# A change to a kernel

A Trainium2 kernel in raw Bass. Each change is traced through the code before it is run; then its result is given, and at the end why.

## The inputs

From the reference program:

~~~python
kernel_name = 'mk_pixart_seq_d4_seqx_r4_d05e4d'
~~~

The reference program's inputs, by name, type and shape:

~~~text
x: float32 [2, 1024, 256]
ctx_1024: float32 [2, 64, 256]
cond_1024: float32 [2, 256]
L0_xcond_Wq: float32 [256, 256]
L0_xcond_bq: float32 [256]
L0_xcond_Wkv: float32 [256, 512]
L0_xcond_bkv: float32 [512]
L0_xcond_Wp: float32 [256, 256]
L0_xcond_bp: float32 [256]
L0_xcond_Wss_q: float32 [256, 512]
L0_xcond_bss_q: float32 [512]
L0_xcond_Wss_kv: float32 [256, 512]
L0_xcond_bss_kv: float32 [512]
L1_xcond_ln_gamma: float32 [256]
L1_xcond_ln_beta: float32 [256]
L1_xcond_Wq: float32 [256, 256]
L1_xcond_Wk: float32 [256, 256]
L1_xcond_Wv: float32 [256, 256]
L1_xcond_router_W: float32 [768, 3]
L1_xcond_router_b: float32 [3]
L1_xcond_e_w1: float32 [3, 768, 512]
L1_xcond_e_b1: float32 [3, 512]
L1_xcond_e_w2: float32 [3, 512, 256]
L1_xcond_e_b2: float32 [3, 256]
L1_xcond_gate_w1: float32 [768, 256]
L1_xcond_gate_b1: float32 [256]
L1_xcond_gate_w2: float32 [256, 256]
L1_xcond_gate_b2: float32 [256]
L1_xcond_out_w: float32 [256, 256]
L1_xcond_out_b: float32 [256]
L2_xcond_W_mod: float32 [256, 1536]
L2_xcond_b_mod: float32 [1536]
L2_xcond_W_qkv: float32 [256, 768]
L2_xcond_b_qkv: float32 [768]
L2_xcond_W_proj: float32 [256, 256]
L2_xcond_b_proj: float32 [256]
L2_xcond_W_qc: float32 [256, 256]
L2_xcond_b_qc: float32 [256]
L2_xcond_W_kvc: float32 [256, 512]
L2_xcond_b_kvc: float32 [512]
L2_xcond_W_cproj: float32 [256, 256]
L2_xcond_b_cproj: float32 [256]
L2_xcond_W_mlp1: float32 [256, 1024]
L2_xcond_b_mlp1: float32 [1024]
L2_xcond_W_mlp2: float32 [1024, 256]
L2_xcond_b_mlp2: float32 [256]
L3_xcond_w_ada: float32 [256, 2304]
L3_xcond_b_ada: float32 [2304]
L3_xcond_w_qkv: float32 [256, 768]
L3_xcond_b_qkv: float32 [768]
L3_xcond_w_so: float32 [256, 256]
L3_xcond_b_so: float32 [256]
L3_xcond_w_q: float32 [256, 256]
L3_xcond_b_q: float32 [256]
L3_xcond_w_kv: float32 [256, 512]
L3_xcond_b_kv: float32 [512]
L3_xcond_w_co: float32 [256, 256]
L3_xcond_b_co: float32 [256]
L3_xcond_w_m1: float32 [256, 2048]
L3_xcond_b_m1: float32 [2048]
L3_xcond_w_m2: float32 [1024, 256]
L3_xcond_b_m2: float32 [256]
~~~

## The kernel

This version passes the check below. Parts that the changes do not touch are left out, as marked.

~~~python
from contextlib import ExitStack
import numpy as np
import concourse.bass as bass
import concourse.mybir as mybir
F32 = mybir.dt.float32
F32R = mybir.dt.float32r
ALU = mybir.AluOpType
ACT = mybir.ActivationFunctionType
X = mybir.AxisListType.X
P = 128
D = 256
KC = D // P
B = 2
L = 1024
T = L // P
NB = 2
TB = T // NB
BLK = TB * P
H = 16
HD = D // H
# ... lines 21 to 23 left out
E = 3
RH = 512
MC = E * RH // P
# ... lines 27 to 30 left out
QK_SCALE = float(HD) ** -0.5
# ... lines 32 to 44 left out
C_BQ2, C_BK2, C_BQC, C_BKC, C_BCP, C_BM1 = 76, 78, 80, 82, 84, 86
C_BQ3, C_BK3, C_BQ3C, C_BK3C, C_BM13 = 94, 96, 98, 100, 102
C_COND = 118
# ... lines 48 to 60 stand in the diff
        base = (nc.sbuf_base + 63) // 64 * 64
        top = [base]
        def at(name, shape, dt, offset):
            return nc.alloc_sbuf_tensor_at(name, shape, dt, offset=offset)
        def keep(name, shape, dt=F32):
            size = int(np.prod(shape[1:])) * 4
            o = top[0]
            top[0] = o + (size + 31) // 32 * 32
            return at(name, shape, dt, o)
        def region(size):
            o = top[0]
            top[0] += size
            return o
        def sem(name):
            return es.enter_context(nc.semaphore(name))
        ident = keep("ident", [P, P])
# ... lines 77 to 84 stand in the diff
        vb2 = keep("vb2", [P, D])
        vb3 = keep("vb3", [P, D])
        rb = keep("rb", [P, E])
        colT = keep("colT", [P, N_COL])
        mod2 = keep("mod2", [P, B, N_MC])
# ... lines 90 to 93 left out
        vw2 = keep("vw2", [P, B, N_VW])
        rc2 = keep("rc2", [P, B, E])
        mod = keep("mod", [P, N_MC])
        v_ctx = keep("v_ctx", [P, 3, HC, 32])
        kw = keep("kw", [P, KC, S + E])
# ... lines 99 to 105 stand in the diff
        mv = keep("mv", [P, NB, TB, 2])
# ... lines 107 to 114 stand in the diff
        rm = keep("rm", [P, NB, TB])
        RA = region(40 * 1024 + 64)
        RC1 = region(34 * 1024)
        RC2 = region(24 * 1024)
        RF = region(48 * 1024)
        assert top[0] <= nc.sbuf_usable_end, (top[0], nc.sbuf_usable_end)
        K1 = 1024
# ... lines 122 to 170 left out
        gT = at("gT", [P, NB, KC, BLK], F32, RC2 + 12 * K1)
        g1 = [at("g1_0", [P, KC, BLK], F32, RC2 + 20 * K1), at("g1_1", [P, KC, BLK], F32, RF + 44 * K1)]
        p1 = at("p1", [P, NB, TB, 2, S], F32, RF + 24 * K1)
        pT = at("pT", [E, NB, BLK], F32, RF + 28 * K1)
        p_bc = at("p_bc", [P, NB, E, BLK], F32, RF + 32 * K1)
# ... lines 176 to 188 stand in the diff
        gelu = at("gelu", [P, 4, BLK], F32, RA + 32 * K1)
        gelus = [at("gelu_hi", [P, 4, BLK], F32R, RF + 16 * K1), at("gelu_lo", [P, 4, BLK], F32R, RF + 40 * K1)]
        gate3 = [at("gate3_0", [P, 4, BLK], F32, RA), at("gate3_1", [P, 4, BLK], F32, RF + 16 * K1)]
        up3 = [at("up3_0", [P, 4, BLK], F32, RA + 8 * K1), at("up3_1", [P, 4, BLK], F32, RF + 24 * K1)]
        taken = at("taken", [P, 2, H * S], F32, RA + 16 * K1)
# ... lines 194 to 196 left out
        ps = es.enter_context(nc.psum_tensor("ps", [P, 8, 512], F32))
        consts_ld, ident_ld, rows_ld, ctx_ld = sem("consts_ld"), sem("ident_ld"), sem("rows_ld"), sem("ctx_ld")
        s_mod_ld, s_kv_ld, s_l1_ld, rc1_ld = sem("s_mod_ld"), sem("s_kv_ld"), sem("s_l1_ld"), sem("rc1_ld")
        ra_ld, rc2_ld, out_stored = sem("ra_ld"), sem("rc2_ld"), [sem("out_stored0"), sem("out_stored1")]
        x_ld = [sem("x_ld0"), sem("x_ld1")]
        set_pe, set_act, set_dve, set_pool = sem("set_pe"), sem("set_act"), sem("set_dve"), sem("set_pool")
        mrow_done, mrow_copied = sem("mrow_done"), sem("mrow_copied")
        dve_step, ctx_var, ctx_rstd = sem("dve_step"), sem("ctx_var"), sem("ctx_rstd")
        begun = sem("begun")
        ve_ready, rstd_ready, xhat_ready = sem("ve_ready"), sem("rstd_ready"), sem("xhat_ready")
        ln_turned, hT_ready = sem("ln_turned"), sem("hT_ready")
        q_done, qT_ready = sem("q_done"), sem("qT_ready")
        kblk_ready, s_ready, s_read, p_exp, p_turned, pT_ready = (sem(n) for n in (
            "kblk_ready", "s_ready", "s_read", "p_exp", "p_turned", "pT_ready"))
        ts_ready, ts_read, top_marked, top_sub, top_exp, top_ready, tp_turned, tpT_ready, tpv_done, to_ready, to_turned, toT_ready = (sem(n) for n in (
            "ts_ready", "ts_read", "top_marked", "top_sub", "top_exp", "top_ready", "tp_turned", "tpT_ready", "tpv_done", "to_ready", "to_turned", "toT_ready"))
        pv_done, o_ready, o_turned, oT_ready = sem("pv_done"), sem("o_ready"), sem("o_turned"), sem("oT_ready")
        y_done, yT_ready, y_turned, x_final = sem("y_done"), sem("yT_ready"), sem("y_turned"), sem("x_final")
        p1s_done, p1_sub, p1_exp, p1_ready, p1_turned, p1T_hi, p1T_ready, vw_hi, vw_ready = (sem(n) for n in (
            "p1s_done", "p1_sub", "p1_exp", "p1_ready", "p1_turned", "p1T_hi", "p1T_ready", "vw_hi", "vw_ready"))
        lg_done, lg_sub, lg_exp, lg_ready, lg_turned, pT_made = (sem(n) for n in (
# ... lines 218 to 233 stand in the diff
        wk_ready, ws_ready, ws_read, wp_exp, wp_turned, wpT_ready, wpv_done, wo_ready = (sem(n) for n in (
            "wk_ready", "ws_ready", "ws_read", "wp_exp", "wp_turned", "wpT_ready", "wpv_done", "wo_ready"))
# ... lines 236 to 260 left out
        def _(sp):
            sp.dma_start(s_ctx[:, :], g["ctx_1024"].rearrange("b s d -> (b s) d")).then_inc(ctx_ld, 16)
            sp.dma_start(ident[:, :], g["c_ident"]).then_inc(ident_ld, 16)
# ... lines 264 to 269 left out
            for tile, name, part in ((s_gev, "L1_xcond_gate_w1", 1), (s_gan, "L1_xcond_gate_w1", 2),
                                     (s_rev, "L1_xcond_router_W", 1), (s_ran, "L1_xcond_router_W", 2)):
                sp.dma_start(tile[:, :, :], rows(g[name][part * D:(part + 1) * D, :])).then_inc(s_l1_ld, 16)
# ... lines 273 to 280 stand in the diff
                sp.dma_start(tile[:, :], g[name][a:z].unsqueeze(0).broadcast_to([P, z - a])).then_inc(consts_ld, 16)
            for i, name in enumerate(("L0_xcond_bkv", "L2_xcond_b_kvc", "L3_xcond_b_kv")):
                sp.dma_start(s_vb[:, i, :], g[name][D:2 * D].unsqueeze(0).broadcast_to([P, D])).then_inc(consts_ld, 16)
            sp.dma_start(b2[:, :], g["L1_xcond_e_b2"]).then_inc(consts_ld, 16)
# ... lines 285 to 293 left out
                sp.dma_start(kw[:, :, S:], rows(g["L1_xcond_router_W"][0:D, :])).then_inc(ra_ld, 16)
                sp.dma_start(w2[:, :, :], g["L1_xcond_e_w2"].rearrange("e (k p) n -> p (e k) n", p=P)).then_inc(ra_ld, 16)
# ... lines 296 to 308 stand in the diff
                sp.wait_ge(w32_done, b * NB * NC_HID + NC_HID)
                load_ra()
# ... lines 311 to 317 left out
                sp.dma_start(ob[SHIFT + BLK:L - SHIFT, :].rearrange("(t p) d -> p t d", p=P), x[:, TB:T - 1, :]).then_inc(out_stored[1], 16)
                sp.dma_start(ob[L - SHIFT:L, :], x[0:SHIFT, T - 1, :]).then_inc(out_stored[1], 16)
                sp.dma_start(ob[0:SHIFT, :], x[SHIFT:P, T - 1, :]).then_inc(out_stored[1], 16)
            sp.sem_inc(out_stored[1], 1)
# ... lines 322 to 329 left out
        def _(pe):
# ... lines 331 to 343 left out
            pe.transpose(ps[:, 0, 0:N_COL], s_rows[0:N_COL, :], ident[0:N_COL, 0:N_COL]).then_inc(set_pe, 1)
# ... lines 345 to 426 left out
            with pe.Fori(0, B) as b:
                def ln(i, k, bank=None):
                    pe.wait_ge(xhat_ready, b * 2 * N_LN + 2 * i + k + 1)
                    turn_block(k, xhat, bank).then_inc(ln_turned, 1)
# ... lines 431 to 529 left out
                def add_evidence(k):
# ... lines 531 to 533 left out
                    for t in range(TB):
                        rows, cols = slice(t * P, (t + 1) * P), slice(MC * P + D, MC * P + D + E)
# ... lines 536 to 551 left out
                for k in range(NB):
                    pe.wait_ge(lg_ready, b * NB + k + 1)
                    pe.sem_inc(passed, 1)
# ... lines 555 to 569 left out
                def routed_out(k):
# ... lines 571 to 573 left out
                    ins.then_inc(y_done, 1)
                for k in range(NB):
# ... lines 576 to 578 left out
                    for m in range(MC + 2):
                        n = k * MC + m
                        if m < MC:
# ... lines 582 to 586 left out
                            through_evidence(bank, m, k).then_inc(h1_done, 1)
                        if m >= 2:
# ... lines 589 to 592 left out
                            ins.then_inc(w2_done, 1)
# ... lines 594 to 609 left out
                pe.wait_ge(v_ready, b * NB + 1)
                linear(2, wqk2, KC, hT[:, 0])
# ... lines 612 to 666 stand in the diff
                        for half in range(2):
                            o = 32 * (2 * e + half)
                            ins = pe.matmul(ps[o:o + 32, 7, :], v2[:, kc, VS * (2 * p + e):VS * (2 * p + e) + 32],
# ... lines 670 to 693 stand in the diff
                        if m == NB:
                            pe.wait_ge(v_ready, b * NB + NB)
                        ins = queries_keys(1, qk, 4 + 2 * qk, (k,))
                        if m == 2 * NB - 1:
# ... lines 698 to 727 stand in the diff
                    residual(2, k, False, wproj, (hT_ready, b * (2 * N_LN + 2) + 6 + k + 1), hT)
                for k in range(NB):
# ... lines 730 to 945 left out
        def _(act):
            def affine(dst, src, scale, bias):
                return act.activation(dst, src, ACT.Identity, bias=bias, scale=scale)
# ... lines 949 to 990 left out
            with act.Fori(0, B) as b:
                act.wait_ge(begun, b + 1)
                def ln(i, k, cols, bank=None):
                    bank = 4 * k if bank is None else bank
                    act.wait_ge(ln_turned, b * 2 * N_LN + 2 * i + k + 1)
                    for c in range(KC):
                        if cols is None:
                            ins = act.activation(hT[:, k, c, :], ps[:, bank + c, :], ACT.Copy)
                        else:
                            table, scale, bias = cols
                            ins = affine(hT[:, k, c, :], ps[:, bank + c, :], table[:, scale + c:scale + c + 1], table[:, bias + c:bias + c + 1])
                        if i == 4:
                            ins = affine(hs[:, k, 0, c, :], ps[:, bank + c, :], table[:, scale + c:scale + c + 1], table[:, bias + c:bias + c + 1])
                    ins.then_inc(hT_ready, 1)
# ... lines 1005 to 1014 left out
                def context_attention(i, norm, norm_cols, col, done, scale, bias, next_ln, cols):
# ... lines 1016 to 1033 left out
                    for t in range(T + 2):
# ... lines 1035 to 1040 left out
                        if t == T - 2:
                            act.wait_ge(y_done, b * 12 + done + 1)
                            residual(0, 0, scale, bias)
                    act.wait_ge(y_done, b * 12 + done + 2)
# ... lines 1045 to 1047 left out
                def evidence_exp(k):
                    act.wait_ge(p1_sub, b * NB + k + 1)
                    act.activation(p1[:, k, :, 0, :], p1[:, k, :, 0, :], ACT.Exp, scale=L1_SCALE).then_inc(p1_exp, 1)
                def evidence_turned(k):
                    act.wait_ge(p1_turned, b * NB + k + 1)
                    act.activation(p1T[:, k, :], ps[:, 4 * k, :], ACT.Copy).then_inc(p1T_hi, 1)
# ... lines 1054 to 1058 left out
                for k in range(NB):
                    act.wait_ge(lg_sub, b * NB + k + 1)
                    act.activation(lg[:, k, :, :], lg[:, k, :, :], ACT.Exp).then_inc(lg_exp, 1)
# ... lines 1062 to 1066 left out
                for k in range(NB):
                    act.wait_ge(lg_turned, b * NB + k + 1)
                    act.activation(pT[:, k, :], ps[0:E, 4 * k + 3, :], ACT.Copy).then_inc(pT_made, 1)
# ... lines 1070 to 1080 left out
                def routed(k):
                    act.wait_ge(w2_done, n0 + k * MC + MC)
# ... lines 1083 to 1085 left out
                for n in range(NB * MC):
                    act.wait_ge(h1_done, n0 + n + 1)
                    if n >= 4:
                        act.wait_ge(w2_done, n0 + n - 3)
                    m = n % MC
                    act.activation(ring[:, n % 4, :], ps[:, n % 4, :], ACT.Silu, bias=mod[:, M_HB + m:M_HB + m + 1]).then_inc(h1_act, 1)
                    if n == MC + 1:
                        routed(0)
                    if n == MC + 10:
                        ln(2, 0, (mod, M_SC_A, M_SH_A), 4)
# ... lines 1096 to 1124 stand in the diff
                        act.wait_ge(ring_ready, u0 + turned[p - 2])
# ... lines 1126 to 1159 stand in the diff
                    for c in range(KC):
                        ins = act.activation(hT[:, k, c, :], ps[:, 4 * k + c, :], ACT.Copy)
                    ins.then_inc(hT_ready, 1)
                for k in range(NB):
                    act.wait_ge(y_done, b * 12 + 4 + k + 1)
# ... lines 1165 to 1195 left out
                def window_exp(u):
                    act.wait_ge(ws_read, u0 + u + 1)
                    act.activation(prob[:, u % 2, :], prob[:, u % 2, :], ACT.Exp, scale=QK_SCALE).then_inc(wp_exp, 1)
                def window_copy(u):
# ... lines 1200 to 1202 left out
                    act.activation(wprobT[:, u % 2, :, :], ps[:, 4:6, :].rearrange("p a (j q) -> p (a j) q", q=P), ACT.Copy).then_inc(wpT_ready, 1)
# ... lines 1204 to 1212 left out
                for k in range(NB):
                    act.wait_ge(y_done, b * 12 + 8 + k + 1)
                    residual(k, 6 * k, M3_G_SA, mod[:, M_BG + 4:M_BG + 4 + KC])
                t0 = b * T
                def top_copy(t):
# ... lines 1218 to 1220 left out
                    act.activation(prob3[:, t % 3, :], ps[:, 0:2, :].rearrange("p a n -> p (a n)"), ACT.Copy).then_inc(ts_read, 1)
# ... lines 1222 to 1224 left out
                def turned(t):
# ... lines 1226 to 1295 left out
        def _(dve):
            steps = [0]
            def link(ins):
                steps[0] += 1
                ins.then_inc(dve_step, 1)
                dve.wait_ge(dve_step, steps[0])
# ... lines 1302 to 1304 left out
            dve.tensor_scalar(s_st[:, 8:9], s_st[:, 7:8], EPS5, None, ALU.add)
            dve.tensor_scalar(s_st[:, 9:10], s_st[:, 7:8], EPS6, None, ALU.add).then_inc(ctx_var, 1)
            dve.wait_ge(ctx_rstd, 1)
            for v in range(2):
                dve.tensor_scalar(s_xh[:, v, :], s_ctx[:, :], s_st[:, 6:7], s_st[:, 10 + v:11 + v], ALU.subtract, ALU.mult)
# ... lines 1310 to 1317 stand in the diff
            def plus_biases(first, bank, lot, lots, chunks):
                n = lots * chunks
# ... lines 1320 to 1370 left out
            with dve.Fori(0, B) as b:
                dve.sem_clear(dve_step)
                steps[0] = 0
                def statistics(i, k):
# ... lines 1375 to 1380 left out
                    dve.tensor_scalar(ve[:, k, :], mv[:, k, :, 1], EPS5 if i < 2 else EPS6, None, ALU.add).then_inc(ve_ready, 1)
# ... lines 1382 to 1469 left out
                def evidence_lo(k):
                    dve.wait_ge(p1T_hi, b * NB + k + 1)
                    dve.tensor_tensor(p1lo[:, k, :], ps[0:S, 4 * k, :], p1T[0:S, k, :].bitcast(F32), ALU.subtract).then_inc(p1T_ready, 1)
# ... lines 1473 to 1479 left out
                for k in range(NB):
# ... lines 1481 to 1485 left out
                    dve.tensor_tensor(lg[:, k, :, :], lg[:, k, :, :], rm[:, k, :].unsqueeze(2).broadcast_to([P, TB, E]), ALU.subtract).then_inc(lg_sub, 1)
# ... lines 1487 to 1493 left out
                def gated(k):
                    dve.wait_ge(y_done, b * 12 + 2 + k + 1)
# ... lines 1496 to 1505 left out
                for n in range(NB * MC):
                    dve.wait_ge(h1_act, n0 + n + 1)
                    dve.tensor_tensor(ring[:, n % 4, :], ring[:, n % 4, :], p_bc[:, n // MC, n % MC // 4, :], ALU.mult).then_inc(h1_ready, 1)
# ... lines 1509 to 1523 left out
                uses = [0]
                def place():
                    n = uses[0]
                    uses[0] += 1
                    dve.wait_ge(ring_ready, u0 + n + 1)
                    return ps[:, 2 * (n % 2):2 * (n % 2) + 2, :].rearrange("p a q -> p (a q)")
                def low_parts(qk):
                    dve.wait_ge(hi_ready, b * 2 * KC + qk + 1)
# ... lines 1532 to 1549 stand in the diff
                    for half in range(2):
                        ins = dve.tensor_tensor(xhat[:, half * TB:(half + 1) * TB, 2 * HD * p:2 * HD * (p + 1)].rearrange("p t (e d) -> p t e d", d=HD),
# ... lines 1552 to 1581 stand in the diff
                n0 = b * NB * NC_HID
                def tokens_lo(k):
                    dve.wait_ge(hT_ready, b * (2 * N_LN + 2) + 10 + k + 1)
                    dve.tensor_tensor(hs[:, k, 1, :, :], hT[:, k, :, :], hs[:, k, 0, :, :].bitcast(F32), ALU.subtract).then_inc(hs_lo, 1)
                def hidden_lo(n):
                    dve.wait_ge(h2_ready, n0 + n + 1)
                    dve.tensor_tensor(gelus[1][:, n % 4, :], gelu[:, n % 4, :], gelus[0][:, n % 4, :].bitcast(F32), ALU.subtract).then_inc(h2_lo, 1)
# ... lines 1589 to 1617 left out
                def window_centre(u):
# ... lines 1619 to 1623 left out
                    dve.tensor_tensor(prob[:, u % 2, :].rearrange("p (h s) -> p h s", s=P), sc,
                                      mx[:, u % 2, 0:HC].unsqueeze(2).broadcast_to([P, HC, P]), ALU.subtract).then_inc(ws_read, 1)
# ... lines 1626 to 1687 left out
                def add(k, bank):
# ... lines 1689 to 1745 left out
        def _(pool):
# ... lines 1747 to 1752 left out
            with pool.Fori(0, B) as b:
                def ln(i, blocks=range(NB)):
                    for k in blocks:
                        pool.wait_ge(ve_ready, b * 2 * N_LN + 2 * i + k + 1)
                        pool.tensor_tensor(rstd[:, k, :], ve[:, k, :], minus_half[:, :], ALU.pow).then_inc(rstd_ready, 1)
                ln(0)
                pool.tensor_copy(vw[:, :], vw2[:, b, :]).then_inc(vw_hi, 1)
                pool.wait_ge(vw_hi, b + 1)
# ... lines 1761 to 1769 stand in the diff
                pool.memset(v2[:, :, H * VS:], 0.0)
                pool.memset(v2[:, :, 0:H * VS].rearrange("p t (h d) -> p t h d", d=VS)[:, :, :, HD:VS], 1.0).then_inc(v2_clear, 1)
                for qk in range(2):
                    pool.wait_ge(hi_ready, b * 2 * KC + 2 + qk + 1)
                    pool.tensor_tensor(dense[2 * qk + 1][:, :], full[qk], dense[2 * qk][:, :].bitcast(F32), ALU.subtract).then_inc(lo_ready, 1)
                ln(3)
                pool.wait_ge(pv2_done, b * T * NP + T * NP)
                pool.sem_inc(passed, 1)
                pool.wait_ge(rc1_ld, 9 * 16)
                for i, (parts, w) in enumerate(((w1s, wm1), (w2s, wm2))):
                    pool.tensor_copy(parts[:, 0, :, :], w[:, :, :]).then_inc(w_hi, 1)
                    pool.wait_ge(w_hi, b * 2 + i + 1)
                    pool.tensor_tensor(parts[:, 1, :, :], w[:, :, :], parts[:, 0, :, :].bitcast(F32), ALU.subtract).then_inc(w_split, 1)
# ... lines 1783 to 1785 left out
                pool.sem_inc(passed, 1)
                pairs = v3[:, :, :, :].rearrange("p t (j o) d -> p (t j) o d", o=2)
                pool.memset(pairs[:, :, 0, HD:2 * HD], 0.0)
                pool.memset(pairs[:, :, 1, 0:HD], 0.0).then_inc(v3_clear, 1)
# ... lines 1790 to 1801 left out
                def centre(t):
                    pool.wait_ge(top_marked, t0 + t + 1)
                    sc = prob3[:, t % 3, :].rearrange("p (h s) -> p h s", s=S)
                    pool.tensor_tensor(sc, sc, m8[:, t % 2, :, 0].unsqueeze(2).broadcast_to([P, H, S]), ALU.subtract).then_inc(top_sub, 1)
# ... lines 1806 to 1811 left out
def constants():
    row = np.arange(P)
    head_mask = (row[:, None] // HD == np.arange(HC)).astype(np.float32)
    ones_ctx = (row[:, None] // S == np.arange(64 - 2 * HD)).astype(np.float32)
# ... lines 1816 to 1835 stand in the diff
    arrays = {n: np.ascontiguousarray(np.asarray(a)) for n, a in inputs.items()}
    arrays.update(constants())
# ... lines 1838 to 1845 left out
~~~

## The check

Each version is built for the chip and then run in the instruction-level simulator with its race detector on. The run must end, and the outputs must be finite and agree with the reference within bounds. A version can fail by a data race, a semaphore race, a deadlock, NaN or inf, wrong values, a read of memory that it has not written, or a refusal by the build. The simulator fills memory that was never written with NaN and refuses most reads of bytes that still belong to an earlier tile.

## Change 1, to the kernel above

~~~diff
--- before.py
+++ after.py
@@ -48,13 +48,15 @@
 N_COL = 122
 N_LN, N_Q, N_RES, N_CA = 8, 3, 8, 3
 NP = H // 2
-N_SCORE = 2 + H * T + NP + NP
-N_SPREAD = 2 * NP
-N_RING = N_SCORE + N_SPREAD
+N_RING = 2 + H * T + NP
+N_KEY = 4 * T * NP + NP
+N_SPR = 12 * 16
 UNITS = H * T
 LEAD = 20
 N_RA = 12 * 16
 N_UNIT = T * KC
+def key_entries(p):
+    return 2 * max(0, 2 * T * (p + 1) + 2 - LEAD) + p + 1
 def build(nc, out, g):
     es = ExitStack()
     with es:
@@ -77,8 +79,6 @@
         head_mask = keep("head_mask", [P, HC])
         ones_ctx = keep("ones_ctx", [P, 32])
         ones_win = keep("ones_win", [P, 2, 32])
-        sel = keep("sel", [P, 4, 4, P], F32R)
-        k_aug = keep("k_aug", [P, 1])
         minus_half = keep("minus_half", [P, TB])
         sel3 = keep("sel3", [E, E, P])
         b2 = keep("b2", [E, D])
@@ -99,7 +99,6 @@
         kT = keep("kT", [P, 3, KC, S])
         rc = keep("rc", [P, E])
         x = keep("x", [P, T, D])
-        s_sel = at("s_sel", [P, 4, 4, P], F32, top[0])
         hT = keep("hT", [P, NB, KC, BLK])
         s_st = at("s_st", [P, 16], F32, top[0])
         st = keep("st", [P, NB, TB, 6])
@@ -107,8 +106,9 @@
         ve = keep("ve", [P, NB, TB])
         rstd = keep("rstd", [P, NB, TB])
         mx = keep("mx", [P, 2, H])
-        mm = keep("mm", [P, 2, T])
-        mh = keep("mh", [P, 2, T], F32R)
+        mm = keep("mm", [P, 2, 2, T])
+        mhl = keep("mhl", [P, 2, 2, 2, T], F32R)
+        mxT = keep("mxT", [4 * T, 2, P], F32R)
         fr = keep("fr", [P, 2, TB, 4])
         r1m = keep("r1m", [P, NB, TB])
         lg = keep("lg", [P, NB, TB, E])
@@ -176,13 +176,13 @@
         rT = [at("rT_0", [P, KC, BLK], F32, RF + 44 * K1), at("rT_1", [P, KC, BLK], F32, RC2 + 20 * K1)]
         qx = at("qx", [P, 4, L], F32R, RA)
         kx = at("kx", [P, 4, L], F32R, RA + 16 * K1)
+        rows_of = [at("qx_rows", [P, 4, L], F32, RA), at("kx_rows", [P, 4, L], F32, RA + 16 * K1)]
         dense = [at(n, [P, L], F32R, o) for n, o in (("q_hi", RC2 + 8 * K1), ("q_lo", RA + 32 * K1),
                                                      ("k_hi", RC2), ("k_lo", RC2 + 4 * K1))]
         v2 = at("v2", [P, T, H * VS + HD], F32, RC2 + 12 * K1)
         pt = at("pt", [P, 8, L], F32, RF + 16 * K1)
         full = [hT[:, qk].rearrange("p c q -> p (c q)") for qk in range(2)]
         accS = at("accS", [P, 2, BLK], F32, RF + 8 * K1)
-        mt = at("mt", [P, T, P], F32, RF + 12 * K1)
         w1s = at("w1s", [P, 2, KC, HID], F32R, RA)
         w2s = at("w2s", [P, 2, NC_HID, D], F32R, RA + 16 * K1)
         hs = at("hs", [P, NB, 2, KC, BLK], F32R, RF + 24 * K1)
@@ -218,16 +218,17 @@
             "lg_done", "lg_sub", "lg_exp", "lg_ready", "lg_turned", "pT_made"))
         g1_done, g1_ready, g2_done, gT_ready, pbc_done, pbc_ready = (sem(n) for n in (
             "g1_done", "g1_ready", "g2_done", "gT_ready", "pbc_done", "pbc_ready"))
-        mt_clear, ot_turned, passed = sem("mt_clear"), sem("ot_turned"), sem("passed")
+        ot_turned, passed = sem("ot_turned"), sem("passed")
+        fill_ld, spread_ld, mrow_ld = sem("fill_ld"), [sem(f"spread_ld{i}") for i in range(4)], [sem("mrow_ld0"), sem("mrow_ld1")]
         h1_done, h1_act, h1_ready, w2_done, rT_ready = (sem(n) for n in (
             "h1_done", "h1_act", "h1_ready", "w2_done", "rT_ready"))
         h2_done, h2_ready, w22_done = sem("h2_done"), sem("h2_ready"), sem("w22_done")
         h3_done, h3_read, h3_ready, w32_done = sem("h3_done"), sem("h3_read"), sem("h3_ready"), sem("w32_done")
         v_done, v_ready, v2_clear = sem("v_done"), sem("v_ready"), sem("v2_clear")
-        ring_ready, ring_read, spread_read, hi_ready, lo_ready, full_done, full_ready = (sem(n) for n in (
-            "ring_ready", "ring_read", "spread_read", "hi_ready", "lo_ready", "full_done", "full_ready"))
-        st_ready, pt_ready, pv2_done, acc_read, mt_ready = (sem(n) for n in (
-            "st_ready", "pt_ready", "pv2_done", "acc_read", "mt_ready"))
+        ring_ready, ring_read, hi_ready, lo_ready, full_done, full_ready = (sem(n) for n in (
+            "ring_ready", "ring_read", "hi_ready", "lo_ready", "full_done", "full_ready"))
+        st_ready, st_read, pv2_done, acc_read, mt_ready = (sem(n) for n in (
+            "st_ready", "st_read", "pv2_done", "acc_read", "mt_ready"))
         w_hi, w_split, hs_lo, h2_lo = sem("w_hi"), sem("w_split"), sem("hs_lo"), sem("h2_lo")
         qk3_done, qk3_ready, v3_done, v3_ready, v3_clear = (sem(n) for n in (
             "qk3_done", "qk3_ready", "v3_done", "v3_ready", "v3_clear"))
@@ -273,8 +274,6 @@
             sp.dma_start(head_mask[:, :], g["c_head_mask"]).then_inc(consts_ld, 16)
             sp.dma_start(ones_ctx[:, :], g["c_ones_ctx"]).then_inc(consts_ld, 16)
             sp.dma_start(ones_win[:, :, :], g["c_ones_win"]).then_inc(consts_ld, 16)
-            sp.dma_start(s_sel[:, :, :, :], g["c_sel"]).then_inc(consts_ld, 16)
-            sp.dma_start(k_aug[:, :], g["c_k_aug"]).then_inc(consts_ld, 16)
             sp.dma_start(sel3[:, :, :], g["c_sel3"]).then_inc(consts_ld, 16)
             for tile, name, a, z in ((vb2, "L2_xcond_b_qkv", 2 * D, 3 * D), (vb3, "L3_xcond_b_qkv", 2 * D, 3 * D),
                                      (rb, "L1_xcond_router_b", 0, E)):
@@ -296,13 +295,45 @@
             load_ra()
             def load_x0(b):
                 sp.dma_start(x[:, 0:TB, :], g["x"][b, SHIFT:SHIFT + BLK, :].rearrange("(t p) d -> p t d", p=P)).then_inc(x_ld[0], 16)
+            def spread(b, p):
+                if p == 0:
+                    sp.wait_ge(ring_read, b * N_RING + 2)
+                if p == NP // 2:
+                    sp.wait_ge(lo_ready, b * 2 + 2)
+                if p >= 4:
+                    sp.wait_ge(st_ready, b * N_KEY + 4 * T * (p - 3) + p - 2)
+                for qk, wide in enumerate(rows_of):
+                    for e in range(2):
+                        r = 32 * (p % 4) + HD * e
+                        for i, part in enumerate(((0, 1, 0), (0, 0, 1))[qk]):
+                            sp.dma_start(wide[64 * e + HD * i:64 * e + HD * (i + 1), p % 4, :], dense[2 * qk + part][r:r + HD, :].bitcast(F32)).then_inc(spread_ld[p % 4], 16)
+            def maximum_rows(b, p):
+                sp.wait_ge(st_read, b * N_KEY + key_entries(p))
+                for e in range(2):
+                    for i in range(2):
+                        r = 64 * e + 3 * HD + i
+                        o = (2 * e + i) * T
+                        sp.dma_start(rows_of[0][r:r + 1, p % 4, :].rearrange("r (t c) -> r t c", c=P), mxT[o:o + T, p % 2, :].bitcast(F32)).then_inc(mrow_ld[p % 2], 16)
+            def self_attention_rows(b):
+                sp.wait_ge(h1_done, b * NB * MC + NB * MC)
+                sp.wait_ge(w2_done, b * NB * MC + NB * MC)
+                for e in range(2):
+                    for i, wide in enumerate(rows_of):
+                        sp.dma_start(wide[64 * e + 3 * HD:64 * e + 64, :, :], g["c_fill"][i]).then_inc(fill_ld, 16)
+                for p in range(4):
+                    spread(b, p)
+                for p in range(NP):
+                    maximum_rows(b, p)
+                    if p >= 1 and p + 3 < NP:
+                        spread(b, p + 3)
             def sequence(b, more):
                 xb = g["x"][b, :, :]
                 sp.wait_ge(out_stored[1], b * 48 + 1)
                 sp.dma_start(x[:, TB:T - 1, :], xb[SHIFT + BLK:L - SHIFT, :].rearrange("(t p) d -> p t d", p=P)).then_inc(x_ld[1], 16)
                 sp.dma_start(x[0:SHIFT, T - 1, :], xb[L - SHIFT:L, :]).then_inc(x_ld[1], 16)
                 sp.dma_start(x[SHIFT:P, T - 1, :], xb[0:SHIFT, :]).then_inc(x_ld[1], 16)
-                sp.wait_ge(ring_read, b * N_SCORE + N_SCORE)
+                self_attention_rows(b)
+                sp.wait_ge(ring_read, b * N_RING + N_RING)
                 sp.wait_ge(pv2_done, b * T * NP + T * NP)
                 sp.dma_start(w3a[:, :, :], rows(g["L3_xcond_w_m1"])).then_inc(rc2_ld, 16)
                 sp.dma_start(w3b[:, :, :], rows(g["L3_xcond_w_m2"])).then_inc(rc2_ld, 16)
@@ -612,55 +643,46 @@
                 residual(1, 1, True)
                 ln(2, 1)
                 values(1)
-                uses, read_by = [0, 0], [None, None]
-                def take(sem, n):
-                    place = uses[0] % 2
+                uses, keys = [0], [0]
+                entry_of = {}
+                def take():
+                    n = uses[0]
                     uses[0] += 1
-                    if read_by[place]:
-                        pe.wait_ge(*read_by[place])
-                    read_by[place] = sem, n
-                    return 2 * place
-                def take_dve():
-                    uses[1] += 1
-                    return take(ring_read, b * N_SCORE + uses[1])
-                def take_act():
-                    return take(spread_read, b * N_SPREAD + uses[0] - uses[1] + 1)
+                    if n >= 2:
+                        pe.wait_ge(ring_read, b * N_RING + n - 1)
+                    return 2 * (n % 2)
+                def take_key():
+                    n = keys[0]
+                    keys[0] += 1
+                    if n >= 3:
+                        pe.wait_ge(st_read, b * N_KEY + n - 2)
+                    return 4 + n % 3
                 def queries_keys(c, qk, bank, blocks=range(NB)):
                     for k in blocks:
                         ins = linear(bank + k, wqk2, qk * KC + c, hT[:, k])
                     return ins
-                def spread(p, qk):
-                    bank = take_act()
-                    for half in range(2):
-                        for part in range(2):
-                            ins = pe.matmul(ps[:, bank + half, :], sel[:, p % 4, 2 * qk + part, :],
-                                            dense[2 * qk + part][:, half * 512:(half + 1) * 512], start=part == 0, stop=part == 1)
-                    ins.then_inc(ring_ready, 1)
                 def query_scores(p, u):
                     e, t = 1 - u % 2, u // 2
-                    r = slice(64 * e, 64 * e + 64)
-                    bank = take_dve()
+                    r = slice(64 * e, 64 * e + 3 * HD)
+                    bank = take()
                     for half in range(2):
                         ins = pe.matmul(ps[:, bank + half, :], qx[r, p % 4, t * P:(t + 1) * P], kx[r, p % 4, half * 512:(half + 1) * 512],
                                         start=True, stop=True)
                     ins.then_inc(ring_ready, 1)
                 def turn_maxima(p):
-                    bank = take_dve()
+                    bank = take_key()
                     pe.wait_ge(mt_ready, b * NP + p + 1)
-                    for t in range(T):
-                        ins = pe.transpose(ps[:, bank + t // TB, t % TB * P:(t % TB + 1) * P], mt[:, t, :], ident[:, :])
-                    ins.then_inc(ring_ready, 1)
+                    pe.transpose(ps[0:4 * T, bank, 0:P], mhl[:, p % 2, :, :, :].rearrange("p e i t -> p (e i t)").bitcast(F32), ident[:, :]).then_inc(st_ready, 1)
                 def key_scores(p, u, half):
                     kc, e = u // 2, u % 2
                     r = slice(64 * e, 64 * e + 64)
-                    n = 2 * (2 * T * p + u) + half
-                    if n >= 3:
-                        pe.wait_ge(pt_ready, b * 4 * T * NP + n - 2)
-                    pe.matmul(ps[:, 4 + n % 3, :], kx[r, p % 4, kc * P:(kc + 1) * P], qx[r, p % 4, half * 512:(half + 1) * 512],
+                    bank = take_key()
+                    entry_of[2 * T * p + u] = keys[0]
+                    pe.matmul(ps[:, bank, :], kx[r, p % 4, kc * P:(kc + 1) * P], qx[r, p % 4, half * 512:(half + 1) * 512],
                               start=True, stop=True).then_inc(st_ready, 1)
                 def weigh_values(w):
                     p, kc = w // T, w % T
-                    pe.wait_ge(pt_ready, b * 4 * T * NP + 4 * w + 4)
+                    pe.wait_ge(st_read, b * N_KEY + entry_of[2 * w + 1])
                     if kc == 0 and p >= 1:
                         pe.wait_ge(acc_read, b * NP + p)
                     for e in range(2):
@@ -670,24 +692,19 @@
                                             pt[:, (2 * kc + e) % 8, half * 512:(half + 1) * 512], start=kc == 0, stop=kc == T - 1)
                     ins.then_inc(pv2_done, 1)
                 def finish(p):
-                    bank = take_dve()
+                    bank = take()
                     pe.wait_ge(acc_read, b * NP + p + 1)
                     for j in range(TB):
                         ins = pe.transpose(ps[:, bank, j * P:(j + 1) * P], accS[:, p % 2, j * P:(j + 1) * P], ident[:, :])
                     ins.then_inc(ring_ready, 1)
                 for qk in range(2):
-                    queries_keys(0, qk, take_dve(), (1,)).then_inc(ring_ready, 1)
-                pe.wait_ge(ring_read, b * N_SCORE + 2)
-                for qk in range(2):
-                    spread(0, qk)
-                with_maximum = []
+                    queries_keys(0, qk, take(), (1,)).then_inc(ring_ready, 1)
                 for n in range(-LEAD, UNITS):
                     (p, u), m = divmod(n, 2 * T), n + LEAD
+                    q, at_m = divmod(m, 2 * T)
                     if n >= 0:
-                        if n == 0:
-                            pe.wait_ge(full_ready, b + 1)
                         if u == 0:
-                            pe.wait_ge(ring_read, b * N_SCORE + with_maximum[p])
+                            pe.wait_ge(mrow_ld[p % 2], b * 4 * 16 * NP // 2 + 4 * 16 * (p // 2 + 1))
                         key_scores(p, u, 0)
                     if m < 2 * NB:
                         qk, k = divmod(m, NB)
@@ -698,30 +715,27 @@
                             ins.then_inc(full_done, 1)
                             pe.wait_ge(v2_clear, b + 1)
                     if m < UNITS:
-                        if m % (2 * T) == 0:
-                            pe.wait_ge(spread_read, b * N_SPREAD + 2 * (m // (2 * T)) + 2)
-                        query_scores(m // (2 * T), m % (2 * T))
+                        if at_m == 0:
+                            if q == 0:
+                                pe.wait_ge(fill_ld, b * 64 + 64)
+                            pe.wait_ge(spread_ld[q % 4], b * 2 * N_SPR + N_SPR * (q // 4 + 1))
+                        query_scores(q, at_m)
                     if n >= 0:
                         key_scores(p, u, 1)
-                    if n >= 5 and n % 4 == 1:
-                        weigh_values((n - 5) // 2)
-                        weigh_values((n - 3) // 2)
-                    q, at_m = divmod(m, 2 * T)
-                    if at_m == 2 and 1 <= q <= NP:
+                    if n >= 4 and n % 2 == 0:
+                        weigh_values((n - 4) // 2)
+                    if at_m == 1 and 1 <= q <= NP:
+                        if q == 1:
+                            pe.wait_ge(full_ready, b + 1)
                         turn_maxima(q - 1)
-                        with_maximum.append(uses[1])
-                    if at_m in (8, 12) and q + 1 < NP:
-                        if q + 1 == NP // 2 and at_m == 8:
-                            pe.wait_ge(lo_ready, b * 2 + 2)
-                        spread(q + 1, (at_m - 8) // 4)
                     if u == 13 and p >= 1:
                         finish(p - 1)
                 weigh_values(T * NP - 2)
                 weigh_values(T * NP - 1)
                 finish(NP - 1)
-                assert uses == [N_RING, N_SCORE]
+                assert uses == [N_RING] and keys == [N_KEY]
                 for k in range(NB):
-                    pe.wait_ge(ring_read, b * N_SCORE + N_SCORE)
+                    pe.wait_ge(ring_read, b * N_RING + N_RING)
                     turn_block(k, xhat).then_inc(ot_turned, 1)
                 pe.wait_ge(rc1_ld, 9 * 16)
                 for k in range(NB):
@@ -1096,29 +1110,28 @@
                 routed(1)
                 ln(2, 1, (mod, M_SC_A, M_SH_A))
                 u0 = b * N_RING
-                uses = [0]
-                def place():
-                    n = uses[0]
-                    uses[0] += 1
-                    act.wait_ge(ring_ready, u0 + n + 1)
-                    return ps[:, 2 * (n % 2):2 * (n % 2) + 2, :].rearrange("p a q -> p (a q)")
+                keys, turned = [0], {}
                 def high_parts(c, qk):
                     if c == 0:
-                        affine(dense[2 * qk][:, :], place(), 1.0, colT[:, C_BQ2 + (C_BK2 - C_BQ2) * qk:C_BQ2 + (C_BK2 - C_BQ2) * qk + 1]).then_inc(hi_ready, 1)
+                        act.wait_ge(ring_ready, u0 + qk + 1)
+                        affine(dense[2 * qk][:, :], ps[:, 2 * qk:2 * qk + 2, :].rearrange("p a q -> p (a q)"), 1.0,
+                               colT[:, C_BQ2 + (C_BK2 - C_BQ2) * qk:C_BQ2 + (C_BK2 - C_BQ2) * qk + 1]).then_inc(hi_ready, 1)
                     else:
                         act.activation(dense[2 * qk][:, :], full[qk], ACT.Copy).then_inc(hi_ready, 1)
-                def spread(p, qk):
-                    if qk == 0:
-                        act.activation(qx[:, p % 4, :], place(), ACT.Copy).then_inc(spread_read, 1)
-                    else:
-                        affine(kx[:, p % 4, :], place(), 1.0, k_aug[:, 0:1]).then_inc(spread_read, 1)
+                def next_key():
+                    n = keys[0]
+                    keys[0] += 1
+                    act.wait_ge(st_ready, b * N_KEY + n + 1)
+                    return 4 + n % 3
+                def maximum_rows(p):
+                    act.activation(mxT[:, p % 2, :], ps[0:4 * T, next_key(), 0:P], ACT.Copy).then_inc(st_read, 1)
                 def probabilities(p, u):
                     for half in range(2):
-                        n = 2 * (2 * T * p + u) + half
-                        act.wait_ge(st_ready, b * 4 * T * NP + n + 1)
-                        if u % 2 == 0 and half == 0 and n >= 16:
-                            act.wait_ge(pv2_done, b * T * NP + n // 4 - 3)
-                        act.activation(pt[:, u % 8, half * 512:(half + 1) * 512], ps[:, 4 + n % 3, :], ACT.Exp, scale=QK_SCALE).then_inc(pt_ready, 1)
+                        n = 2 * T * p + u
+                        bank = next_key()
+                        if u % 2 == 0 and half == 0 and n >= 8:
+                            act.wait_ge(pv2_done, b * T * NP + n // 2 - 3)
+                        act.activation(pt[:, u % 8, half * 512:(half + 1) * 512], ps[:, bank, :], ACT.Exp, scale=QK_SCALE).then_inc(st_read, 1)
                 def outputs(p):
                     act.wait_ge(pv2_done, b * T * NP + T * p + T)
                     if p >= 2:
@@ -1126,34 +1139,31 @@
                     act.activation(accS[:, p % 2, :], ps[:, 7, :], ACT.Copy).then_inc(acc_read, 1)
                 for qk in range(2):
                     high_parts(0, qk)
-                for qk in range(2):
-                    spread(0, qk)
                 act.wait_ge(full_done, b + 1)
                 for qk in range(2):
                     col = (C_BQ2, C_BK2)[qk] + 1
                     ins = affine(full[qk], ps[:, 4 + 2 * qk:6 + 2 * qk, :].rearrange("p a q -> p (a q)"), 1.0, colT[:, col:col + 1])
                 ins.then_inc(full_ready, 1)
-                turned = []
+                act.wait_ge(full_ready, b + 1)
+                for i in range(4):
+                    act.wait_ge(spread_ld[i], b * 2 * N_SPR + N_SPR)
+                for qk in range(2):
+                    high_parts(1, qk)
+                scored = 2
                 for n in range(-LEAD, UNITS):
                     (p, u), m = divmod(n, 2 * T), n + LEAD
+                    q, at_m = divmod(m, 2 * T)
+                    if m < UNITS:
+                        scored += 1
                     if n >= 0:
                         probabilities(p, u)
-                    if m < UNITS:
-                        uses[0] += 1
-                    if u == 2 and p >= 1:
+                    if at_m == 1 and 1 <= q <= NP:
+                        maximum_rows(q - 1)
+                    if u == 4 and p >= 1:
                         outputs(p - 1)
-                    q, at_m = divmod(m, 2 * T)
-                    if at_m == 2 and 1 <= q <= NP:
-                        uses[0] += 1
-                    if at_m in (8, 12) and q + 1 < NP:
-                        spread(q + 1, (at_m - 8) // 4)
-                    if q + 1 == NP // 2 - 1 and at_m in (11, 13):
-                        if at_m == 11:
-                            act.wait_ge(full_ready, b + 1)
-                        high_parts(1, (at_m - 11) // 2)
                     if u == 13 and p >= 1:
-                        uses[0] += 1
-                        turned.append(uses[0])
+                        scored += 1
+                        turned[p - 1] = scored
                 outputs(NP - 1)
                 for k in range(NB):
                     act.wait_ge(ot_turned, b * NB + k + 1)
@@ -1310,8 +1320,7 @@
             dve.tensor_copy(s_xh[:, 2, :], s_ctx[:, :]).then_inc(set_dve, 1)
             dve.wait_ge(set_pe, 1)
             dve.tensor_copy(colT[:, :], ps[:, 0, 0:N_COL]).then_inc(set_dve, 1)
-            dve.wait_ge(consts_ld, 13 * 16)
-            dve.tensor_copy(sel[:, :, :, :], s_sel[:, :, :, :])
+            dve.wait_ge(consts_ld, 11 * 16)
             link(dve.memset(v_ctx2[:, :, :, :, :], 0.0))
             dve.wait_ge(set_dve, 2)
             dve.wait_ge(set_pe, 3)
@@ -1532,18 +1541,13 @@
                     col = (C_BQ2, C_BK2)[qk]
                     dve.scalar_tensor_tensor(dense[2 * qk + 1][:, :], place(), colT[:, col:col + 1], dense[2 * qk][:, :].bitcast(F32),
                                              ALU.add, ALU.subtract).then_inc(ring_read, 1)
-                def query_maximum(u):
+                def query_maximum(p, u):
                     e, t = 1 - u % 2, u // 2
-                    return dve.tensor_reduce(mm[:, e, t:t + 1], place(), X, ALU.max).then_inc(ring_read, 1)
+                    return dve.tensor_reduce(mm[:, p % 2, e, t:t + 1], place(), X, ALU.max).then_inc(ring_read, 1)
                 def maxima(p):
-                    dve.wait_ge(ring_read, b * N_SCORE + reads())
-                    link(dve.tensor_copy(mh[:, :, :], mm[:, :, :]))
-                    cols = mt[:, :, :].rearrange("p t (e c) -> p e t c", e=2)
-                    dve.tensor_copy(cols[:, :, :, 48], mh[:, :, :].bitcast(F32))
-                    dve.tensor_tensor(cols[:, :, :, 49], mm[:, :, :], mh[:, :, :].bitcast(F32), ALU.subtract).then_inc(mt_ready, 1)
-                    dve.wait_ge(mt_ready, b * NP + p + 1)
-                def add_maxima(p):
-                    dve.tensor_tensor(qx[:, p % 4, :], place(), qx[:, p % 4, :].bitcast(F32), ALU.add).then_inc(ring_read, 1)
+                    dve.wait_ge(ring_read, u0 + uses[0])
+                    link(dve.tensor_copy(mhl[:, p % 2, :, 0, :], mm[:, p % 2, :, :]))
+                    dve.tensor_tensor(mhl[:, p % 2, :, 1, :], mm[:, p % 2, :, :], mhl[:, p % 2, :, 0, :].bitcast(F32), ALU.subtract).then_inc(mt_ready, 1)
                 def finish(p):
                     acc = place()[:, 0:BLK].rearrange("p (j e h c) -> p j e h c", j=TB, e=2, h=2)
                     link(dve.reciprocal(fr[:, p % 2, :, :].rearrange("p j (e h) -> p j e h", h=2), acc[:, :, :, :, HD]))
@@ -1552,30 +1556,19 @@
                                                 acc[:, :, :, half, 0:HD],
                                                 fr[:, p % 2, :, :].rearrange("p j (e h) -> p j e h", h=2)[:, :, :, half].unsqueeze(3).broadcast_to([P, TB, 2, HD]), ALU.mult)
                     ins.then_inc(ring_read, 1)
-                spreads = [0]
-                def reads():
-                    return uses[0] - spreads[0]
                 for qk in range(2):
                     low_parts(qk)
-                uses[0] += 2
-                spreads[0] += 2
-                dve.wait_ge(mt_clear, b + 1)
                 for n in range(-LEAD, UNITS):
                     (p, u), m = divmod(n, 2 * T), n + LEAD
                     q, at_m = divmod(m, 2 * T)
                     if m < UNITS:
-                        query_maximum(at_m)
-                    if at_m == 2 and 1 <= q <= NP:
-                        add_maxima(q - 1)
-                    if at_m in (8, 12) and q + 1 < NP:
-                        uses[0] += 1
-                        spreads[0] += 1
+                        query_maximum(q, at_m)
+                        if at_m == 2 * T - 1:
+                            maxima(q)
                     if u == 13 and p >= 1:
                         finish(p - 1)
-                    if m < UNITS and at_m == 2 * T - 1:
-                        maxima(q)
                 finish(NP - 1)
-                assert uses[0] == N_RING and reads() == N_SCORE
+                assert uses[0] == N_RING
                 build_keys(1)
                 residual_norm(2)
                 context_attention(1, 3)
@@ -1761,9 +1754,6 @@
                 pool.tensor_tensor(vw[S:2 * S, :], vw2[S:2 * S, b, :], vw[S:2 * S, :].bitcast(F32), ALU.subtract).then_inc(vw_ready, 1)
                 pool.wait_ge(vw_ready, b + 1)
                 ln(1)
-                pool.wait_ge(y_done, b * 12 + 2)
-                pool.sem_inc(passed, 1)
-                pool.memset(mt[:, :, :], 0.0).then_inc(mt_clear, 1)
                 ln(2)
                 pool.wait_ge(y_turned, b * 2 * N_RES + 4)
                 pool.sem_inc(passed, 1)
@@ -1816,20 +1806,12 @@
     ones_win = np.zeros((P, 2, 2 * HD), np.float32)
     ones_win[:, 0, :HD] = 1
     ones_win[:, 1, HD:] = 1
-    sel = np.zeros((P, 4, 4, P), np.float32)
-    d = np.arange(HD)
-    for pp in range(4):
-        for e in range(2):
-            r = 32 * pp + HD * e + d
-            for part, places in enumerate(((0, 2), (1,), (0, 1), (2,))):
-                for place in places:
-                    sel[r, pp, part, 64 * e + HD * place + d] = 1
-    k_aug = np.zeros((P, 1), np.float32)
-    k_aug[[48, 49, 64 + 48, 64 + 49]] = -1
+    fill = np.zeros((2, HD, 4, L), np.float32)
+    fill[1, 0:2] = -1
     sel3 = np.zeros((E, E, P), np.float32)
     sel3[np.arange(E), np.arange(E)] = 1
     return {"c_ident": np.eye(P, dtype=np.float32), "c_head_mask": head_mask, "c_ones_ctx": ones_ctx,
-            "c_ones_win": ones_win, "c_sel": sel, "c_k_aug": k_aug, "c_sel3": sel3}
+            "c_ones_win": ones_win, "c_fill": fill, "c_sel3": sel3}
 def kernel(**inputs):
     import concourse.bacc as bacc
     from concourse.bass_utils import run_bass_kernel_spmd
~~~

### Trace

1. Hunks in order.
- Constants: `N_RING = 2 + 128 + 8 = 138`, `N_KEY = 4*8*8 + 8 = 264`, `N_SPR = 192`, `key_entries(p)`.
- `sel`, `k_aug`, `s_sel`, `mh` and `mt` go. `mm` gains a parity dimension; `mhl` and `mxT` ([32, 2, 128], F32R) are new.
- `rows_of`: F32 tensors at the offsets of the F32R tensors `qx` and `kx`.
- Semaphores: `mt_clear`, `spread_read` and `pt_ready` go; `fill_ld`, `spread_ld[0..3]`, `mrow_ld[0..1]` and `st_read` come.
- SP: two constant loads go; DMAs now build the rows of `qx` and `kx` (`spread`, `maximum_rows`, fill).
- PE: `take` rings over banks 0-3 and `take_key` over banks 4-6; one transpose per pair; new waits.
- ACT: `next_key`, the `mxT` copy, an earlier `high_parts(1, qk)`, `outputs` at u == 4.
- DVE: `consts_ld` 13 to 11, new `maxima`, `add_maxima` removed.
- Pool: the `mt` memset block is removed.
- Constants: `c_fill` replaces `c_sel` and `c_k_aug`.

2. Counts. Two `consts_ld` DMAs are removed and 13 becomes 11. Whether other engines wait on `consts_ld` is not printed. `take` runs 2 + 128 + 8 = 138 times and `take_key` 256 + 8 = 264 times, as the asserts require. `spread` issues 2*2*3 = 12 DMAs, or 192; each slot gets two spreads per sequence, matching `b * 2 * N_SPR`. `mrow_ld` gets 64 per pair and 256 per sequence per parity, and `b * 4 * 16 * NP // 2` is 256b. All agree.

3. `key_entries`. `turn_maxima(p)` runs at m = 16(p+1) + 1, so n = 16p - 3.
- p = 0: n = -3, entry 1; formula 2*max(0, -2) + 1 = 1.
- p = 1: n = 13, after 28 scores and one turn, entry 30; formula 2*14 + 2 = 30.
- p = 7: n = 109, 220 + 8 = 228; formula 2*110 + 8 = 228.
ACT runs `probabilities` and then `maximum_rows` in the same order, so the banks `4 + n % 3` match.

4. Does `spread(b, p)` for p >= 4 overwrite a slot still being read? For p = 4 it waits `st_ready >= 32 + 2 = 34`. Pair 0's last key score is at n = 15: 32 scores plus turns 0 and 1 make entry 34. For p = 7 the wait is 128 + 5 = 133; pair 3 ends at n = 63 with 128 scores and turns 0 to 4. The matmul's own increment closes it. The earlier mrow DMA into that slot was waited for by PE before those scores.

5. Deadlock? SP order is fill, spreads 0-3, `maximum_rows(0)`, `maximum_rows(1)` (entry 30), spread 4 (entry 34), `maximum_rows(2)` (entry 63). PE needs `mrow_ld[1]` at n = 16 and spread 4 at m = 64, n = 44, both after their triggers. Spread 7 needs entry 133 (n = 63) and is used at n = 92. ACT's waits on all four `spread_ld` need only `ring_read >= 2`, which follows `hi_ready` 1 and 2. `lo_ready >= 2` follows `high_parts(1, qk)`. No cycle appears.

6. Semaphore ambiguity. A slot's second spread is issued after PE passed its first wait for that slot. ACT also waits on each `spread_ld[i]` at 192; spread 4 follows `lo_ready`, which follows ACT's waits. `maximum_rows(p + 2)` follows entry `key_entries(p + 2)`, later than PE's wait for pair p. Each wait has one set of increments behind it.

7. `dense` reuse. ACT rewrites the hi parts only after `act.wait_ge(spread_ld[i], ...)` for all four slots. Pool rewrites the lo parts after `hi_ready >= 3 + qk`. DVE's reads of the hi parts precede the spreads through `ring_read >= 2`. At the end, the `w3a` load into the reused region follows `ring_read >= N_RING`, after PE waited on spreads 4-7. Ordered.

8. Banks 4-7 against `full`. The first key entry is `turn_maxima(0)` on bank 4, and `pe.wait_ge(full_ready, b + 1)` stands just before it. Bank 7 is first written by `weigh_values(0)` at n = 4, later still.

9. `pt` and bank 7. At n = 4, `weigh_values(0)` waits on `entry_of[1]`, which was set at half 1 of unit 1, so both units are covered. ACT at n = 8 waits `pv2_done >= 1`, the reader of slots 0 and 1. `weigh_values(7)` runs at n = 18; `outputs(0)` runs on ACT at n = 20 after `probabilities(1, 4)`; PE issues both key scores of n = 20 before `weigh_values(8)` waits `acc_read >= 1`. The loop's last `weigh_values` is at n = 126 with w = 61, and 62 and 63 follow. `turned[p - 2]` with the dict holds finish(p - 2)'s entry (`ring_ready`), set at u == 13 of pair p - 1.

10. `mm`, `mhl`, `mxT`. `maxima` waits `ring_read >= u0 + uses[0]`, and `link` orders its copy before the subtract. `mhl[p % 2]` is rewritten after ring entries that PE issued behind `turn_maxima(p - 2)`; the Trainium skill, "TensorE: Matmul & The Clock Gate", states that matmuls finish in program order. `mxT[:, p % 2]` is rewritten after entry `key_entries(p)`, which follows PE's wait on `mrow_ld` for p - 2. These hold.

11. Fill against mrow DMA: PE waits `fill_ld` at m = 0, ahead of every key entry, so rows 48 and 49 are ordered. The fill into RA follows `h1_done` and `w2_done`; the other layer-1 users of RA are left out. The removed Pool block took `y_done >= 2` and one `passed` increment; no printed line waits on `passed`.

12. Shape of the mrow DMA. The destination is one partition viewed as [1, 8, 128]; the source `mxT[o:o + T, p % 2, :]` is [8, 128]. The element counts agree, and partitions come from dim 0 on both sides. Row order (e i t) matches `o = (2 * e + i) * T`.

13. Operand legality under the new names. Every byte of `qx` and `kx` is now written only through `rows_of`, an F32 tensor, by SP DMAs. The removed writers were ACT and DVE instructions with F32R outputs. PE still reads `qx[r, ...]` and `kx[r, ...]` as F32R. The Trainium skill, "DMA: Bandwidth & Descriptors", says a float32r destination always casts and casts need GpSimd; the alias avoids that refusal, so the DMAs themselves are plain F32 copies. The consequence is that no instruction writes `qx` or `kx` under that name or as F32R. In sequence 0 those bytes last belong to other RA tensors and then to `qx_rows` and `kx_rows`. The first read is `query_scores(0, 0)` at m = 0, on `qx[64:112, 0, 0:128]`. The simulator refuses most reads of bytes that belong to another tile, and this matmul read meets that condition on every schedule. Whether the build objects earlier to an F32R operand with no F32R producer, the Trainium skill does not say. The new 48-row operands start at partition 0 or 64, a legal tile position.

14. Values. q rows are (hi, lo, hi, max hi, max lo) and k rows (hi, hi, lo, -1, -1, zeros), the same layout as the old `sel` and `k_aug`. The arithmetic is unchanged.

15. Weighing. Counts, waits and values close. The one finding that does not depend on schedule is step 13: the first matmul reads `qx` and `kx`, which nothing writes under those names. A build refusal of the same operand would come first, but no printed line shows one; a race in RA on omitted lines is only possible. The forecast is a refused read at `query_scores(0, 0)`.

Verdict before the run: it reads memory that it has not written, or goes out of bounds (chance of passing: 22 in 100).

### Result

The version read memory that it had not written, or went out of bounds.

~~~text
RuntimeError: Attempt to read data for sbuf tensor qx_160 (id: 117) accessed memory that's potentially conflicting with
  - qx_rows_162 (line 66, 
~~~

## Trying a fix

Step 13 found this fault: `qx_160` is the F32R tensor that the score matmuls read, and `qx_rows_162` is the F32 alias that the SP DMAs write. The cut message names only that pair, but `kx` and `kx_rows` repeat it. `rows_of` must become F32 views of the tensors read.

~~~diff
--- before.py
+++ after.py
@@ -177,5 +177,5 @@
         qx = at("qx", [P, 4, L], F32R, RA)
         kx = at("kx", [P, 4, L], F32R, RA + 16 * K1)
-        rows_of = [at("qx_rows", [P, 4, L], F32, RA), at("kx_rows", [P, 4, L], F32, RA + 16 * K1)]
+        rows_of = [wide[:, :, :].bitcast(F32) for wide in (qx, kx)]
         dense = [at(n, [P, L], F32R, o) for n, o in (("q_hi", RC2 + 8 * K1), ("q_lo", RA + 32 * K1),
                                                      ("k_hi", RC2), ("k_lo", RC2 + 4 * K1))]
~~~

The fill, the spreads and the maximum rows now write `qx` and `kx` themselves through F32 views, so the matmuls read bytes owned by their own tensor, and both sides of each DMA stay F32. Offsets, counts and space are unchanged. The risk is a build that now sees F32 DMA writes behind F32R matmul operands, which the separate names hid, or a race that the refused first read kept from showing. Passing is somewhat likelier than not. Chance of passing: 57 in 100.

The patched version was refused by the build.

~~~text
DOES NOT COMPILE: [INTERNAL_ERROR] [NCC_INLA001] Unhandled exception with message: === BIR verification failed ===
Reason: Instruction output is consumed by FP32r matmult I-1533 but is not rounded to FP32r
Instruction: I-266
Opcode: DMACopy
Instruction Source: (DMACopy: I-266)Source Kernel "kernel:"File "kernel.py",line 322
Output index: 0
Argument AP:
Access Pattern: [[4096,16],[1,4096]]
Offset: 196608
Memory Location: {kx_161}@SB<0,88128>(128x16384)#Internal DebugInfo: <kx_161||[128, 4, 1024]>
[cut]
~~~

### A second try, on top of the first

The run shows the first try fell short: writing `qx` and `kx` as F32 exposed a rule that the aliases hid. `I-266` is a `DMACopy` into `kx_161`; pattern `[[4096,16],[1,4096]]` at offset 196608 is 48 * 4096, so 16 partitions from partition 48: the fill of `kx` for `e = 0`. FP32r matmul `I-1533` consumes it, yet it is not rounded to FP32r. The spreads and maximum rows have the same F32 outputs. The backtrace is cut. The fill must output F32R, and the other writers are given F32R outputs with it. By the Trainium skill, "DMA: Bandwidth & Descriptors", such a destination casts, and casts belong on the GpSimd queue. So all these DMAs move from SP to Pool, with `qx` and `kx` as destinations. Pool issues slots 0-3 before its `hi_ready` waits, and the rest after its own `lo_ready` increments, because ACT's `high_parts(1, qk)` waits for slots 0-3.

~~~diff
--- before.py
+++ after.py
@@ -177,5 +177,5 @@
         qx = at("qx", [P, 4, L], F32R, RA)
         kx = at("kx", [P, 4, L], F32R, RA + 16 * K1)
-        rows_of = [wide[:, :, :].bitcast(F32) for wide in (qx, kx)]
+        rows_of = [qx, kx]
         dense = [at(n, [P, L], F32R, o) for n, o in (("q_hi", RC2 + 8 * K1), ("q_lo", RA + 32 * K1),
                                                      ("k_hi", RC2), ("k_lo", RC2 + 4 * K1))]
@@ -296,35 +296,4 @@
             def load_x0(b):
                 sp.dma_start(x[:, 0:TB, :], g["x"][b, SHIFT:SHIFT + BLK, :].rearrange("(t p) d -> p t d", p=P)).then_inc(x_ld[0], 16)
-            def spread(b, p):
-                if p == 0:
-                    sp.wait_ge(ring_read, b * N_RING + 2)
-                if p == NP // 2:
-                    sp.wait_ge(lo_ready, b * 2 + 2)
-                if p >= 4:
-                    sp.wait_ge(st_ready, b * N_KEY + 4 * T * (p - 3) + p - 2)
-                for qk, wide in enumerate(rows_of):
-                    for e in range(2):
-                        r = 32 * (p % 4) + HD * e
-                        for i, part in enumerate(((0, 1, 0), (0, 0, 1))[qk]):
-                            sp.dma_start(wide[64 * e + HD * i:64 * e + HD * (i + 1), p % 4, :], dense[2 * qk + part][r:r + HD, :].bitcast(F32)).then_inc(spread_ld[p % 4], 16)
-            def maximum_rows(b, p):
-                sp.wait_ge(st_read, b * N_KEY + key_entries(p))
-                for e in range(2):
-                    for i in range(2):
-                        r = 64 * e + 3 * HD + i
-                        o = (2 * e + i) * T
-                        sp.dma_start(rows_of[0][r:r + 1, p % 4, :].rearrange("r (t c) -> r t c", c=P), mxT[o:o + T, p % 2, :].bitcast(F32)).then_inc(mrow_ld[p % 2], 16)
-            def self_attention_rows(b):
-                sp.wait_ge(h1_done, b * NB * MC + NB * MC)
-                sp.wait_ge(w2_done, b * NB * MC + NB * MC)
-                for e in range(2):
-                    for i, wide in enumerate(rows_of):
-                        sp.dma_start(wide[64 * e + 3 * HD:64 * e + 64, :, :], g["c_fill"][i]).then_inc(fill_ld, 16)
-                for p in range(4):
-                    spread(b, p)
-                for p in range(NP):
-                    maximum_rows(b, p)
-                    if p >= 1 and p + 3 < NP:
-                        spread(b, p + 3)
             def sequence(b, more):
                 xb = g["x"][b, :, :]
@@ -333,5 +302,4 @@
                 sp.dma_start(x[0:SHIFT, T - 1, :], xb[L - SHIFT:L, :]).then_inc(x_ld[1], 16)
                 sp.dma_start(x[SHIFT:P, T - 1, :], xb[0:SHIFT, :]).then_inc(x_ld[1], 16)
-                self_attention_rows(b)
                 sp.wait_ge(ring_read, b * N_RING + N_RING)
                 sp.wait_ge(pv2_done, b * T * NP + T * NP)
@@ -1760,7 +1728,37 @@
                 pool.memset(v2[:, :, H * VS:], 0.0)
                 pool.memset(v2[:, :, 0:H * VS].rearrange("p t (h d) -> p t h d", d=VS)[:, :, :, HD:VS], 1.0).then_inc(v2_clear, 1)
+                def spread(p):
+                    if p == 0:
+                        pool.wait_ge(ring_read, b * N_RING + 2)
+                    if p == NP // 2:
+                        pool.wait_ge(lo_ready, b * 2 + 2)
+                    if p >= 4:
+                        pool.wait_ge(st_ready, b * N_KEY + 4 * T * (p - 3) + p - 2)
+                    for qk, wide in enumerate(rows_of):
+                        for e in range(2):
+                            r = 32 * (p % 4) + HD * e
+                            for i, part in enumerate(((0, 1, 0), (0, 0, 1))[qk]):
+                                pool.dma_start(wide[64 * e + HD * i:64 * e + HD * (i + 1), p % 4, :], dense[2 * qk + part][r:r + HD, :].bitcast(F32)).then_inc(spread_ld[p % 4], 16)
+                def maximum_rows(p):
+                    pool.wait_ge(st_read, b * N_KEY + key_entries(p))
+                    for e in range(2):
+                        for i in range(2):
+                            r = 64 * e + 3 * HD + i
+                            o = (2 * e + i) * T
+                            pool.dma_start(rows_of[0][r:r + 1, p % 4, :].rearrange("r (t c) -> r t c", c=P), mxT[o:o + T, p % 2, :].bitcast(F32)).then_inc(mrow_ld[p % 2], 16)
+                pool.wait_ge(h1_done, b * NB * MC + NB * MC)
+                pool.wait_ge(w2_done, b * NB * MC + NB * MC)
+                for e in range(2):
+                    for i, wide in enumerate(rows_of):
+                        pool.dma_start(wide[64 * e + 3 * HD:64 * e + 64, :, :], g["c_fill"][i]).then_inc(fill_ld, 16)
+                for p in range(4):
+                    spread(p)
                 for qk in range(2):
                     pool.wait_ge(hi_ready, b * 2 * KC + 2 + qk + 1)
                     pool.tensor_tensor(dense[2 * qk + 1][:, :], full[qk], dense[2 * qk][:, :].bitcast(F32), ALU.subtract).then_inc(lo_ready, 1)
+                for p in range(NP):
+                    maximum_rows(p)
+                    if p >= 1 and p + 3 < NP:
+                        spread(p + 3)
                 ln(3)
                 pool.wait_ge(pv2_done, b * T * NP + T * NP)
~~~

Every writer of `qx` and `kx` then outputs F32R, the fill that the refusal names included. DMA counts, semaphores and space stay as they were. Pool's order has no visible cycle: `ln(3)` and the `pv2_done` wait come after the last maximum rows. New risks are the build's view of a casting DMA into F32R, descriptor limits on the Pool queue, and a race not seen so far because no run has got past the first score. An even chance is fair. Chance of passing: 52 in 100.

The patched version passed the check.

Taken with the two refusals, the pass bears out that `qx` and `kx` need writers under their own names, and the fill an F32R output; the patched version was not run on a chip. The patch cures both faults and keeps the DMA-built rows. It gives up the separate SP queue: Pool's `lo_ready` work now stands behind its waits for the fill and for `spread(0)`, and `ln(3)` also stands behind the waits of the later spreads and of `maximum_rows`. Keeping `.bitcast(F32)` on the sources was not tested apart from the rest.

## Why change 1 failed

Two rules decide the case. The check refuses most reads of bytes that belong to another tensor, a matmul's here among them, whatever semaphores order them. The build, as its refusal of the first try shows, wants an output that an FP32r matmul consumes, here that of the fill's DMA, to be rounded to FP32r.

Before the change both held: ACT's `spread` and DVE's `add_maxima` wrote `qx` and `kx` by name, with F32R outputs. The change's `rows_of` broke both at once and hid the second fault, since the build found no writer under the names that PE reads. A view of the right tensor restores the name alone; a casting DMA into it restores both.

The semaphores order these writes before the reads, so the code shows no stale read. Whether a chip is harmed by float32r operands written as plain float32 was not tested.

The trace in hindsight. Step 13 decided it, by the right cause: nothing writes `qx` or `kx` under those names. The first message confirms the tensor pair, not the instruction.

Step 13's open doubt, whether the build objects to an F32R operand without an F32R producer, has two answers. With no writer under the operand's name the build accepted it; with an F32 DMA under that name it refused.

The counts 138, 264, 192, 256, 30, 34, 63, 133 and 228 recompute correctly, and step 9's "set at u == 13 of pair p - 1" matches `turned[p - 1] = scored`. The failing run stopped before it could test steps 4 to 10. The patched version keeps the counts and waits of `spread` and `maximum_rows` and passed, which supports them, except that step 5's order on SP now runs on Pool. Steps 2 and 11 rested on left-out lines.

To carry over. When a change declares a second tensor at an existing tensor's offset, find the name under which the bytes of each read were last written: if it is not the reader's own, the simulator refuses most such reads, a matmul's as here, however well they are ordered. Then check each writer's output dtype too, because the second name can hide a build rule on what the reader consumes.
